# A change to a kernel

A Trainium2 kernel in Tile. Each change is traced through the code before it is run; then its result is given, and at the end why.

## The inputs

From the reference program:

~~~python
kernel_name = 'mk_sandwich_d1_jaxref_r8_2bfc5d'
~~~

The reference program's inputs, by name, type and shape:

~~~text
L0_attn_x: float32 [8, 512, 128]
L0_attn_wq: float32 [1, 128, 128]
L0_attn_wk: float32 [1, 128, 128]
L0_attn_wv: float32 [1, 128, 128]
L0_attn_wo: float32 [1, 128, 128]
L0_ffn_g1: float32 [128]
L0_ffn_g2: float32 [128]
L0_ffn_w_down: float32 [128, 64]
L0_ffn_wq: float32 [64, 64]
L0_ffn_wk: float32 [64, 64]
L0_ffn_wv: float32 [64, 64]
L0_ffn_w_up: float32 [64, 128]
L0_ffn_router_w: float32 [128, 8]
L0_ffn_w1: float32 [8, 128, 256]
L0_ffn_w2: float32 [8, 256, 128]
L0_ffn_w3: float32 [8, 128, 256]
~~~

## The kernel

This version passes the check below.

~~~python
from contextlib import ExitStack
import concourse.bass as bass
import concourse.tile as tile
from concourse import mybir
from concourse.masks import make_identity
from concourse._compat import with_exitstack
F32 = mybir.dt.float32
BF16 = mybir.dt.bfloat16
AF = mybir.ActivationFunctionType
ALU = mybir.AluOpType
AX = mybir.AxisListType
P = 128
EPS = 1e-5
NEG = -1e30
NEG_BF = -(2.0**100)
@with_exitstack
def kernel_body(
    ctx: ExitStack,
    tc: tile.TileContext,
    x: bass.AP,
    a_wq: bass.AP,
    a_wk: bass.AP,
    a_wv: bass.AP,
    a_wo: bass.AP,
    g1: bass.AP,
    g2: bass.AP,
    w_down: bass.AP,
    f_wq: bass.AP,
    f_wk: bass.AP,
    f_wv: bass.AP,
    w_up: bass.AP,
    router_w: bass.AP,
    w1: bass.AP,
    w2: bass.AP,
    w3: bass.AP,
    rope_a: bass.AP,
    rope_f: bass.AP,
    out: bass.AP,
):
    nc = tc.nc
    B, T, D = x.shape
    NT = T // P
    L = w_down.shape[1]
    H, HD, HP = 16, 4, 32
    NG = H // 4
    HR, S9 = 64, 9 * HD
    E, _, F = w1.shape
    FC = F // P
    GB = B // 2
    GT = GB * NT
    const = ctx.enter_context(tc.tile_pool(name="const", bufs=1))
    keep = ctx.enter_context(tc.tile_pool(name="keep", bufs=1))
    work = ctx.enter_context(tc.tile_pool(name="work", bufs=2))
    deep = ctx.enter_context(tc.tile_pool(name="deep", bufs=4))
    stat = ctx.enter_context(tc.tile_pool(name="stat", bufs=2))
    ps2 = ctx.enter_context(tc.tile_pool(name="ps2", bufs=3, space=bass.MemoryType.PSUM))
    ps1 = ctx.enter_context(tc.tile_pool(name="ps1", bufs=1, space=bass.MemoryType.PSUM))
    po1 = ctx.enter_context(tc.tile_pool(name="po1", bufs=1, space=bass.MemoryType.PSUM))
    def wide(name):
        return ps2.tile([P, 2, 512], F32, tag="wide", name=name)
    def bank(name):
        return ps1.tile([P, 512], F32, tag="bank", name=name)
    x_all = keep.tile([P, B * NT, D], F32, name="x_all")
    for b in range(B):
        nc.sync.dma_start(
            out=x_all[:, b * NT : (b + 1) * NT, :],
            in_=x[b].rearrange("(t p) d -> p t d", p=P),
        )
    wqk = const.tile([P, 2, 2, D], F32, name="wqk")
    for i, w in enumerate((a_wq, a_wk)):
        nc.scalar.dma_start(out=wqk[:, i, 0, :], in_=w[0])
        nc.scalar.dma_start(out=wqk[:, i, 1, 0 : D // 2], in_=w[0][:, D // 2 : D])
        nc.scalar.dma_start(out=wqk[:, i, 1, D // 2 : D], in_=w[0][:, 0 : D // 2])
    ropea = const.tile([P, 2, T], F32, name="ropea")
    nc.scalar.dma_start(out=ropea, in_=rope_a)
    wv = const.tile([P, D], F32, name="wv")
    nc.scalar.dma_start(out=wv, in_=a_wv[0])
    wo = const.tile([P, D], F32, name="wo")
    nc.scalar.dma_start(out=wo, in_=a_wo[0])
    wdown = const.tile([P, L], F32, name="wdown")
    nc.gpsimd.dma_start(out=wdown, in_=w_down)
    wqkv = const.tile([L, 3, L], F32, name="wqkv")
    for i, w in enumerate((f_wq, f_wk, f_wv)):
        nc.gpsimd.dma_start(out=wqkv[:, i, :], in_=w)
    wup = const.tile([L, D], F32, name="wup")
    nc.gpsimd.dma_start(out=wup, in_=w_up)
    wr = const.tile([P, E], F32, name="wr")
    nc.gpsimd.dma_start(out=wr, in_=router_w)
    g1c = const.tile([P, 1], F32, name="g1c")
    nc.gpsimd.dma_start(out=g1c, in_=g1.rearrange("(p o) -> p o", o=1))
    g2c = const.tile([P, 1], F32, name="g2c")
    nc.gpsimd.dma_start(out=g2c, in_=g2.rearrange("(p o) -> p o", o=1))
    ropef = const.tile([P, NT, 2, HD], F32, name="ropef")
    nc.gpsimd.dma_start(out=ropef, in_=rope_f.rearrange("(t p) s d -> p t s d", p=P))
    w1s = const.tile([P, E, F], F32, name="w1s")
    w3s = const.tile([P, E, F], F32, name="w3s")
    w2s = const.tile([P, E, FC, D], F32, name="w2s")
    for s in range(2):
        es = slice(s * E // 2, (s + 1) * E // 2)
        nc.sync.dma_start(out=w1s[:, es, :], in_=w1[es].rearrange("e d f -> d e f"))
        nc.sync.dma_start(out=w3s[:, es, :], in_=w3[es].rearrange("e d f -> d e f"))
        nc.sync.dma_start(
            out=w2s[:, es, :, :], in_=w2[es].rearrange("e (c f) d -> f e c d", f=P)
        )
    ident = const.tile([P, P], F32, name="ident")
    make_identity(nc, ident)
    ident_bf = const.tile([P, P], BF16, name="ident_bf")
    nc.vector.tensor_copy(ident_bf, ident)
    def causal(name, dtype, fill, queries_on_partitions):
        m = const.tile([P, P], dtype, name=name)
        nc.gpsimd.memset(m, 0.0)
        sign = 1 if queries_on_partitions else -1
        nc.gpsimd.affine_select(
            out=m,
            in_=m,
            compare_op=ALU.is_ge,
            fill=fill,
            base=0,
            pattern=[[-sign, P]],
            channel_multiplier=sign,
        )
        return m
    mask_a = causal("mask_a", F32, NEG, True)
    mask_q = causal("mask_q", BF16, NEG_BF, True)
    mask_k = causal("mask_k", BF16, NEG_BF, False)
    order = const.tile([P, E], F32, name="order")
    for e in range(E):
        nc.gpsimd.memset(order[:, e : e + 1], float(E - e))
    def ring(name, n, width, dtype, ones):
        pads = []
        for i in range(n):
            pad = keep.tile([P, NT, 4, width], dtype, name=f"{name}{i}")
            nc.gpsimd.memset(pad, 0.0)
            if ones(i) is not None:
                nc.gpsimd.memset(pad[:, :, :, ones(i)], 1.0)
            pads.append(pad)
        return pads
    qpads = ring("qpad", 3, HR, BF16, lambda i: None)
    kpads = ring("kpad", 2, HR, BF16, lambda i: slice(S9, S9 + 3))
    vpads = ring("vpad", NG, HP, F32, lambda i: slice(i * 2 * HD + HD, i * 2 * HD + HD + 1))
    h_all = keep.tile([P, B * NT, D], F32, name="h_all")
    tT_all = keep.tile([P, B, T], F32, name="tT_all")
    gate_all = keep.tile([P, B * NT, E], F32, name="gate_all")
    def root(dst, src):
        sd = stat.tile([P, src.shape[1]], F32, tag="sd", name="sd")
        nc.scalar.activation(sd, src, AF.Sqrt)
        nc.vector.reciprocal(dst, sd)
    def ln_stats(src, n0, tag, n=GT):
        st = stat.tile([P, n, 6], F32, tag="bnst", name=f"bnst_{tag}_{n0}")
        mv = stat.tile([P, n, 2], F32, tag=f"mv_{tag}", name=f"mv_{tag}_{n0}")
        for i in range(n):
            nc.vector.bn_stats(st[:, i, :], src[:, n0 + i, :])
        for i in range(n):
            nc.vector.bn_aggr(mv[:, i, :], st[:, i, :])
        ve = stat.tile([P, n], F32, tag="ve", name=f"ve_{tag}_{n0}")
        nc.vector.tensor_scalar(ve, mv[:, :, 1], EPS, None, ALU.add)
        rstd = stat.tile([P, n], F32, tag=f"rstd_{tag}", name=f"rstd_{tag}_{n0}")
        root(rstd, ve)
        return mv, rstd
    def ln_apply(dst, src, st, i):
        mv, rstd = st
        nc.vector.tensor_scalar(
            dst, src, mv[:, i, 0:1], rstd[:, i : i + 1], ALU.subtract, ALU.mult
        )
    def rms_stats(src, n0, tag):
        ss = stat.tile([P, GT], F32, tag="ss", name=f"ss_{tag}_{n0}")
        for i in range(GT):
            sq = work.tile([P, D], F32, tag="sq", name=f"sq_{tag}_{n0}_{i}", bufs=1)
            nc.scalar.activation(
                sq, src[:, n0 + i, :], AF.Square, accum_out=ss[:, i : i + 1]
            )
        ve = stat.tile([P, GT], F32, tag="ve", name=f"vr_{tag}_{n0}")
        nc.vector.tensor_scalar(ve, ss, 1.0 / D, EPS, ALU.mult, ALU.add)
        rs = stat.tile([P, GT], F32, tag=f"rms_{tag}", name=f"rms_{tag}_{n0}")
        root(rs, ve)
        return rs
    def transposed(src, name, rows=P):
        ps = bank(name)
        for t in range(NT):
            nc.tensor.transpose(ps[:rows, t * P : (t + 1) * P], src[:, t, :], ident)
        return ps
    def attn_front(b, st):
        xn = work.tile([P, NT, D], F32, tag="xn", name=f"xn_{b}")
        for t in range(NT):
            ln_apply(xn[:, t, :], x_all[:, b * NT + t, :], st, (b % GB) * NT + t)
        ps = transposed(xn, f"xnT_ps_{b}")
        xnT = work.tile([P, T], F32, tag="xnT", name=f"xnT_{b}")
        nc.scalar.copy(xnT, ps)
        roped = []
        for i in range(2):
            pq = wide(f"pq_{b}_{i}")
            for s in range(2):
                nc.tensor.matmul(pq[:, s, :], wqk[:, i, s, :], xnT, start=True, stop=True)
            two = deep.tile([P, 2, T], F32, tag="pk", name=f"two_{b}_{i}", bufs=5)
            nc.vector.tensor_tensor(two, pq, ropea, ALU.mult)
            r = work.tile([P, T], F32, tag=f"roped{i}", name=f"roped_{b}_{i}")
            nc.gpsimd.tensor_tensor(r, two[:, 0, :], two[:, 1, :], ALU.add)
            roped.append(r)
        pv = bank(f"pv_{b}")
        for t in range(NT):
            nc.tensor.matmul(
                pv[:, t * P : (t + 1) * P], xnT[:, t * P : (t + 1) * P], wv, start=True, stop=True
            )
        v = work.tile([P, NT, D], F32, tag="v", name=f"v_{b}")
        nc.scalar.copy(v, pv.rearrange("p (t d) -> p t d", d=D))
        return roped[0], roped[1], v
    def attn_back(b, q, k, v):
        probs = []
        sums = work.tile([P, NT], F32, tag="sums", name=f"sums_{b}")
        for half in range(NT // 2):
            sc = wide(f"sc_{b}_{half}")
            for i in range(2):
                t = 2 * half + i
                n = (t + 1) * P
                nc.tensor.matmul(
                    sc[:, i, :n], q[:, t * P : n], k[:, :n], start=True, stop=False
                )
                nc.tensor.matmul(sc[:, i, t * P : n], ident, mask_a, start=False, stop=True)
            for i in range(2):
                t = 2 * half + i
                n = (t + 1) * P
                nmax = deep.tile([P, 1], F32, tag="nmax", name=f"nmax_{b}_{t}")
                nc.vector.tensor_reduce(nmax, sc[:, i, :n], AX.X, ALU.max, negate=True)
                p = deep.tile([P, T], F32, tag="p", name=f"p_{b}_{t}")
                nc.scalar.activation(
                    p[:, :n], sc[:, i, :n], AF.Exp, bias=nmax, accum_out=sums[:, t : t + 1]
                )
                probs.append(p)
        pT = work.tile([P, NT, T], F32, tag="pT", name=f"pT_{b}", bufs=1)
        for t in range(NT):
            ps = bank(f"pT_ps_{b}_{t}")
            for j in range(t + 1):
                nc.tensor.transpose(
                    ps[:, j * P : (j + 1) * P], probs[t][:, j * P : (j + 1) * P], ident
                )
            nc.vector.tensor_copy(
                pT[:, 0 : t + 1, t * P : (t + 1) * P],
                ps.rearrange("p (j c) -> p j c", c=P)[:, 0 : t + 1, :],
            )
        po = bank(f"po_{b}")
        for j in range(NT):
            nc.tensor.matmul(
                po[:, j * P :], v[:, j, :], pT[:, j, j * P :], start=(j == 0), stop=(j == NT - 1)
            )
        oT = work.tile([P, T], F32, tag="oT", name=f"oT_{b}")
        nc.scalar.copy(oT, po)
        rinv = work.tile([P, NT], F32, tag="rinv", name=f"rinv_{b}")
        nc.vector.reciprocal(rinv, sums)
        pr = bank(f"pr_{b}")
        for t in range(NT):
            nc.tensor.matmul(
                pr[:, t * P : (t + 1) * P], oT[:, t * P : (t + 1) * P], wo, start=True, stop=True
            )
        nc.vector.tensor_tensor(
            h_all[:, b * NT : (b + 1) * NT, :],
            pr.rearrange("p (t d) -> p t d", d=D),
            rinv.unsqueeze(2).to_broadcast([P, NT, D]),
            ALU.mult,
        )
    def between(gr):
        n0 = gr * GT
        st = ln_stats(h_all, n0, "r")
        for i in range(GT):
            ln_apply(h_all[:, n0 + i, :], h_all[:, n0 + i, :], st, i)
        for b in range(GB):
            n = slice(n0 + b * NT, n0 + (b + 1) * NT)
            nc.gpsimd.tensor_tensor(x_all[:, n, :], x_all[:, n, :], h_all[:, n, :], ALU.add)
        st = ln_stats(x_all, n0, "h")
        for i in range(GT):
            ln_apply(h_all[:, n0 + i, :], x_all[:, n0 + i, :], st, i)
        return rms_stats(h_all, n0, "h")
    def split(thirds, x, shape, tag, name, bufs):
        a, b, c = thirds
        nc.gpsimd.tensor_copy(a, x)
        r = work.tile(shape, F32, tag=tag, name=name, bufs=bufs)
        nc.gpsimd.tensor_tensor(r, x, a, ALU.subtract)
        yield
        nc.gpsimd.tensor_copy(b, r)
        nc.gpsimd.tensor_tensor(c, r, b, ALU.subtract)
    made = {}
    def ffn_front(b, rs):
        hs = work.tile([P, NT, D], F32, tag="xn", name=f"hs_{b}")
        for t in range(NT):
            i = (b % GB) * NT + t
            nc.vector.tensor_scalar(
                hs[:, t, :], h_all[:, b * NT + t, :], rs[:, i : i + 1], None, ALU.mult
            )
        yield
        ps = transposed(hs, f"hT_ps_{b}")
        hT = work.tile([P, T], F32, tag="xnT", name=f"hT_{b}")
        nc.scalar.activation(hT, ps, AF.Copy, scale=g1c)
        yield
        pc = bank(f"pc_{b}")
        nc.tensor.matmul(pc[:L, :], wdown, hT, start=True, stop=True)
        cT = work.tile([L, T], F32, tag="cT", name=f"cT_{b}")
        nc.scalar.copy(cT, pc[:L, :])
        yield
        pw = wide(f"pqkv_{b}").rearrange("p a (c n) -> p (a c) n", c=2)
        for t in range(NT):
            nc.tensor.matmul(
                pw[:, t, : 3 * L],
                cT[:, t * P : (t + 1) * P],
                wqkv.rearrange("p a n -> p (a n)"),
                start=True,
                stop=True,
            )
        qk = pw[:, :, : 2 * L].rearrange("p t (h d) -> p t h d", d=HD)
        straight = work.tile([P, NT, 2 * H, HD], F32, tag="straight", name=f"straight_{b}", bufs=1)
        nc.vector.tensor_tensor(
            straight,
            qk,
            ropef[:, :, 0, :].unsqueeze(2).to_broadcast([P, NT, 2 * H, HD]),
            ALU.mult,
        )
        crossed = work.tile([P, NT, 2 * H, HD], F32, tag="crossed", name=f"crossed_{b}", bufs=1)
        for i in range(2):
            nc.vector.tensor_tensor(
                crossed[:, :, :, i::2],
                qk[:, :, :, 1 - i :: 2],
                ropef[:, :, 1, i::2].unsqueeze(2).to_broadcast([P, NT, 2 * H, HD // 2]),
                ALU.mult,
            )
        vs = work.tile([P, NT, H, HD], F32, tag="vs", name=f"vs_{b}")
        nc.scalar.copy(vs, pw[:, :, 2 * L : 3 * L].rearrange("p t (h d) -> p t h d", d=HD))
        yield
        rot = straight
        nc.gpsimd.tensor_tensor(rot, straight, crossed, ALU.add)
        yield
        thirds = work.tile([P, NT, 2 * H, 5 * HD], BF16, tag="thirds", name=f"thirds_{b}")
        yield from split(
            [thirds[:, :, :, i * HD : (i + 1) * HD] for i in range(3)],
            rot,
            [P, NT, 2 * H, HD],
            "crossed",
            f"left_{b}",
            1,
        )
        yield
        nc.gpsimd.tensor_copy(
            thirds[:, :, H : 2 * H, 3 * HD : 5 * HD], thirds[:, :, H : 2 * H, 0 : 2 * HD]
        )
        made[b] = thirds, vs
    class Unit:
        def __init__(self, n):
            self.b, self.g = divmod(n, NG)
            self.n = n
            self.name = f"{self.b}_{self.g}"
            self.p = {}
            self.sc = {}
        def rows(self, pad, first, step):
            for r in range(3):
                nc.gpsimd.tensor_copy(
                    pad[:, :, :, r * 3 * HD : (r + 1) * 3 * HD],
                    made[self.b][0][
                        :, :, first + self.g : first + H : NG, r * step : r * step + 3 * HD
                    ],
                )
        def queries(self):
            self.qpad = qpads[self.n % len(qpads)]
            self.rows(self.qpad, 0, 0)
        def keys(self):
            self.kpad = kpads[self.n % len(kpads)]
            self.rows(self.kpad, H, HD)
        def values(self):
            nc.gpsimd.tensor_copy(
                vpads[self.g][:, :, :, self.g * 2 * HD : self.g * 2 * HD + HD],
                made[self.b][1][:, :, self.g :: NG, :],
            )
        def turned(self, pad, tag, engine, bufs):
            ps = ps1.tile([P, 2, T], BF16, tag="bank", name=f"{tag}_{self.name}_ps")
            for pair in range(2):
                for t in range(NT):
                    nc.tensor.transpose(
                        ps[:, pair, t * P : (t + 1) * P],
                        pad[:, t, 2 * pair : 2 * pair + 2, :].rearrange("p h r -> p (h r)"),
                        ident_bf,
                    )
            sb = deep.tile([P, 2, T], BF16, tag=tag, name=f"{tag}_{self.name}", bufs=bufs)
            if engine is nc.scalar:
                nc.scalar.copy(sb, ps)
            else:
                nc.vector.tensor_copy(sb, ps)
            return sb
        def turn_q(self):
            self.qT = self.turned(self.qpad, "qT", nc.vector, 2)
            self.nm = work.tile([P, NT, 4], F32, tag="nm", name=f"nm_{self.name}")
        def turn_k(self):
            self.kT = self.turned(self.kpad, "kT", nc.scalar, 3)
        def turn_m(self):
            self.mT = self.turned(self.qpad, "mT", nc.scalar, 2)
        def rowwise(self, t, pairs):
            n = (t + 1) * P
            sc = self.sc[t, pairs] = wide(f"sm_{self.name}_{t}_{pairs[0]}")
            for c, pair in enumerate(pairs):
                for i in range(2):
                    at = slice(i * HR, i * HR + S9)
                    nc.tensor.matmul(
                        sc[:, i, c * n : (c + 1) * n],
                        self.qT[at, pair, t * P : n],
                        self.kT[at, pair, :n],
                        start=(c == 0),
                        stop=False,
                    )
        def highest(self, t, pairs):
            n, w = (t + 1) * P, len(pairs)
            sc = self.sc.pop((t, pairs))
            for i in range(2):
                nc.tensor.matmul(
                    sc[:, i, : w * n].rearrange("p (c n) -> p c n", n=n)[:, :, t * P : n],
                    ident_bf,
                    mask_q.unsqueeze(1).to_broadcast([P, w, P]),
                    start=False,
                    stop=True,
                )
            nc.vector.tensor_reduce(
                self.nm[:, t, :].rearrange("p (c i) -> p i c", i=2)[:, :, pairs[0] : pairs[0] + w],
                sc[:, :, : w * n].rearrange("p i (c n) -> p i c n", n=n),
                AX.X,
                ALU.max,
                negate=True,
            )
        def lower(self):
            for _ in split(
                [self.qpad[:, :, :, S9 + i] for i in range(3)],
                self.nm,
                [P, NT, 4],
                "nmr",
                f"nmr_{self.name}",
                2,
            ):
                pass
        def columnwise(self, parts):
            sc = self.sc[parts] = wide(f"sT_{self.name}_{parts[0][0]}_{parts[0][1]}")
            c = 0
            for j, pair in parts:
                n = T - j * P
                for i in range(2):
                    at = slice(i * HR, i * HR + S9 + 3)
                    nc.tensor.matmul(
                        sc[:, i, c : c + n],
                        self.kT[at, pair, j * P : (j + 1) * P],
                        self.mT[at, pair, j * P :],
                        start=(c == 0),
                        stop=False,
                    )
                c += n
        def weights(self, parts):
            sc = self.sc.pop(parts)
            p = deep.tile(
                [P, 2, T], F32, tag="pk", name=f"pk_{self.name}_{parts[0][0]}_{parts[0][1]}", bufs=5
            )
            c = 0
            for j, pair in parts:
                last, c = c, c + T - j * P
                self.p[j, pair] = p[:, :, last:c]
            blocks = sc[:, :, : last + P].rearrange("p i (c n) -> p i c n", n=P)
            for i in range(2):
                nc.tensor.matmul(
                    blocks[:, i, :: max(last // P, 1), :],
                    ident_bf,
                    mask_k.unsqueeze(1).to_broadcast([P, len(parts), P]),
                    start=False,
                    stop=True,
                )
            nc.scalar.activation(p[:, :, :c], sc[:, :, :c], AF.Exp, scale=HD**-0.5)
        def weigh(self, j):
            if (self.g, j) == (0, 0):
                made[self.b] += (po1.tile([P, T], F32, tag="po", name=f"po_{self.b}"),)
            po = made[self.b][2]
            for h in range(4):
                nc.tensor.matmul(
                    po[h * HP : (h + 1) * HP, j * P :],
                    vpads[self.g][:, j, h, :],
                    self.p[j, h // 2][:, h % 2, :],
                    start=(self.g == 0 and j == 0),
                    stop=(self.g == NG - 1 and j == 2),
                )
    def ffn_back(b):
        po = made.pop(b)[2]
        oT = work.tile([P, T], F32, tag="oT", name=f"foT_{b}")
        nc.scalar.copy(oT, po)
        yield
        pn = bank(f"pn_{b}")
        for t in range(NT):
            nc.tensor.transpose(pn[:, t * P : (t + 1) * P], oT[:, t * P : (t + 1) * P], ident)
        pn8 = pn.rearrange("p (n d) -> p n d", d=2 * HD)
        rinv = work.tile([P, NT * H], F32, tag="frinv", name=f"frinv_{b}")
        nc.vector.reciprocal(rinv, pn8[:, :, HD])
        o_nat = work.tile([P, NT, L], F32, tag="o_nat", name=f"o_nat_{b}", bufs=1)
        nc.vector.tensor_tensor(
            o_nat.rearrange("p t (h d) -> p (t h) d", d=HD),
            pn8[:, :, 0:HD],
            rinv.unsqueeze(2).to_broadcast([P, NT * H, HD]),
            ALU.mult,
        )
        yield
        yield
        ps = transposed(o_nat, f"onT_ps_{b}", rows=L)
        onT = work.tile([L, T], F32, tag="cT", name=f"onT_{b}")
        nc.scalar.copy(onT, ps[:L, :])
        yield
        pu = bank(f"pu_{b}")
        for t in range(NT):
            nc.tensor.matmul(
                pu[:, t * P : (t + 1) * P], onT[:, t * P : (t + 1) * P], wup, start=True, stop=True
            )
        n = slice(b * NT, (b + 1) * NT)
        nc.vector.tensor_tensor(
            h_all[:, n, :], h_all[:, n, :], pu.rearrange("p (t d) -> p t d", d=D), ALU.add
        )
    def route(gr):
        n0 = gr * GT
        rs = rms_stats(h_all, n0, "t")
        yield
        logits = work.tile([P, GT, E], F32, tag="logits", name=f"logits_{gr}")
        for bb in range(GB):
            b = gr * GB + bb
            ts = work.tile([P, NT, D], F32, tag="xn", name=f"ts_{b}")
            for t in range(NT):
                i = bb * NT + t
                nc.vector.tensor_scalar(
                    ts[:, t, :], h_all[:, n0 + i, :], rs[:, i : i + 1], None, ALU.mult
                )
            yield
            ps = transposed(ts, f"tT_ps_{b}")
            nc.scalar.activation(tT_all[:, b, :], ps, AF.Copy, scale=g2c)
            yield
            pl = bank(f"pl_{b}")
            for t in range(NT):
                nc.tensor.matmul(
                    pl[:, t * E : (t + 1) * E],
                    tT_all[:, b, t * P : (t + 1) * P],
                    wr,
                    start=True,
                    stop=True,
                )
            nc.vector.tensor_copy(
                logits[:, bb * NT : (bb + 1) * NT, :],
                pl[:, : NT * E].rearrange("p (t e) -> p t e", e=E),
            )
            yield
        def tmp(tag):
            return work.tile([P, GT, E], F32, tag=tag, name=f"{tag}_{gr}")
        def one(tag):
            return work.tile([P, GT], F32, tag=tag, name=f"{tag}_{gr}")
        def spread(a):
            return a.unsqueeze(2).to_broadcast([P, GT, E])
        orders = order.unsqueeze(1).to_broadcast([P, GT, E])
        tt, red = nc.vector.tensor_tensor, nc.vector.tensor_reduce
        top = one("top")
        red(top, logits, AX.X, ALU.max)
        tt(logits, logits, spread(top), ALU.subtract)
        probs = tmp("probs")
        nc.scalar.activation(probs, logits, AF.Exp)
        yield
        total = one("total")
        red(total, probs, AX.X, ALU.add)
        rtotal = one("rtotal")
        nc.vector.reciprocal(rtotal, total)
        tt(probs, probs, spread(rtotal), ALU.mult)
        def first_of_largest(src, n):
            m = one(f"m{n}")
            red(m, src, AX.X, ALU.max)
            eq = tmp("eq")
            tt(eq, src, spread(m), ALU.is_equal)
            tt(eq, eq, orders, ALU.mult)
            f = one("f")
            red(f, eq, AX.X, ALU.max)
            oh = tmp(f"oh{n}")
            tt(oh, eq, spread(f), ALU.is_equal)
            return m, oh
        yield
        m1, oh1 = first_of_largest(probs, 1)
        yield
        rest = tmp("rest")
        nc.vector.scalar_tensor_tensor(rest, oh1, -2.0, probs, ALU.mult, ALU.add)
        m2, oh2 = first_of_largest(rest, 2)
        yield
        tt(oh1, oh1, oh2, ALU.add)
        tt(oh1, oh1, probs, ALU.mult)
        tt(m1, m1, m2, ALU.add)
        rm = one("rm")
        nc.vector.reciprocal(rm, m1)
        tt(gate_all[:, n0 : n0 + GT, :], oh1, spread(rm), ALU.mult)
    def experts(b):
        def hidden(e):
            hid = deep.tile([P, FC, T], F32, tag="pk", name=f"hid_{b}_{e}", bufs=5)
            for c in range(FC):
                ph = wide(f"ph_{b}_{e}_{c}")
                for i, w in enumerate((w1s, w3s)):
                    nc.tensor.matmul(
                        ph[:, i, :],
                        w[:, e, c * P : (c + 1) * P],
                        tT_all[:, b, :],
                        start=True,
                        stop=True,
                    )
                sil = deep.tile([P, T], F32, tag="p", name=f"sil_{b}_{e}_{c}")
                nc.scalar.activation(sil, ph[:, 0, :], AF.Silu)
                nc.vector.tensor_tensor(hid[:, c, :], sil, ph[:, 1, :], ALU.mult)
            return hid
        def collect(e, hid):
            py = bank(f"py_{b}_{e}")
            for t in range(NT):
                for c in range(FC):
                    nc.tensor.matmul(
                        py[:, t * P : (t + 1) * P],
                        hid[:, c, t * P : (t + 1) * P],
                        w2s[:, e, c, :],
                        start=(c == 0),
                        stop=(c == FC - 1),
                    )
            for t in range(NT):
                n = b * NT + t
                nc.vector.scalar_tensor_tensor(
                    h_all[:, n, :],
                    py[:, t * P : (t + 1) * P],
                    gate_all[:, n, e : e + 1],
                    h_all[:, n, :],
                    ALU.mult,
                    ALU.add,
                )
        pending = None
        for e in range(E):
            hid = hidden(e)
            if pending is not None:
                collect(*pending)
            pending = (e, hid)
        collect(*pending)
    def finish(b):
        st = ln_stats(h_all, b * NT, "o", NT)
        y = work.tile([P, NT, D], F32, tag="xn", name=f"y_{b}")
        for t in range(NT):
            ln_apply(y[:, t, :], h_all[:, b * NT + t, :], st, t)
        nc.gpsimd.tensor_tensor(y, y, x_all[:, b * NT : (b + 1) * NT, :], ALU.add)
        nc.sync.dma_start(out=out[b].rearrange("(t p) d -> p t d", p=P), in_=y)
    sts = [ln_stats(x_all, 0, "x")]
    roots = []
    front = attn_front(0, sts[0])
    sts.append(ln_stats(x_all, GT, "x"))
    for b in range(B):
        after = attn_front(b + 1, sts[(b + 1) // GB]) if b + 1 < B else None
        attn_back(b, *front)
        front = after
        if b == GB:
            roots.append(between(0))
    for _ in ffn_front(0, roots[0]):
        pass
    roots.append(between(1))
    side, later = [], []
    def aside():
        for tasks in (side, later):
            while tasks:
                try:
                    return next(tasks[0])
                except StopIteration:
                    tasks.pop(0)
    N = B * NG
    units = [Unit(n) for n in range(N)]
    def period(n):
        def of(i):
            return units[i] if 0 <= i < N else None
        before, u, v, w = of(n - 1), of(n), of(n + 1), of(n + 2)
        A, C, AC = (0,), (1,), (0, 1)
        if u and u.g == 2 and u.b + 2 < B:
            side.append(ffn_front(u.b + 2, roots[(u.b + 2) // GB]))
        if v:
            v.rowwise(3, A)
            v.highest(3, A)
        if w:
            w.values()
            w.queries()
        if before:
            before.weigh(1)
            before.weigh(3)
        if u:
            u.turn_m()
        if v:
            v.rowwise(3, C)
            v.highest(3, C)
        if before:
            before.weigh(2)
            if before.g == NG - 1:
                side.insert(0, ffn_back(before.b))
                if before.b == GB - 1:
                    later.append(route(0))
        aside()
        if v:
            v.rowwise(2, A)
        if u:
            u.columnwise(((0, 0),))
            u.weights(((0, 0),))
        if v:
            v.highest(2, A)
        if w:
            w.keys()
        aside()
        if v:
            v.rowwise(2, C)
        if u:
            u.columnwise(((0, 1),))
            u.weights(((0, 1),))
        if v:
            v.highest(2, C)
        if w:
            w.turn_q()
        if v:
            v.rowwise(1, AC)
        if u:
            u.columnwise(((1, 0), (3, 0)))
            u.weights(((1, 0), (3, 0)))
        if v:
            v.highest(1, AC)
        aside()
        if v:
            v.rowwise(0, AC)
        if u:
            u.columnwise(((1, 1), (3, 1)))
            u.weights(((1, 1), (3, 1)))
        if v:
            v.highest(0, AC)
            v.lower()
        if w:
            w.turn_k()
        if u:
            u.columnwise(((2, 0), (2, 1)))
            u.weights(((2, 0), (2, 1)))
            u.weigh(0)
        aside()
    with tc.manual_schedule():
        side.append(ffn_front(1, roots[0]))
        for w in units[:1]:
            w.values()
            w.queries()
            w.keys()
            w.turn_q()
            w.turn_k()
        for n in range(-1, N + 1):
            period(n)
        while side or later:
            aside()
    experts(0)
    for _ in route(1):
        pass
    for b in range(1, B):
        experts(b)
        finish(b - 1)
    finish(B - 1)
_INS = [
    "L0_attn_x",
    "L0_attn_wq",
    "L0_attn_wk",
    "L0_attn_wv",
    "L0_attn_wo",
    "L0_ffn_g1",
    "L0_ffn_g2",
    "L0_ffn_w_down",
    "L0_ffn_wq",
    "L0_ffn_wk",
    "L0_ffn_wv",
    "L0_ffn_w_up",
    "L0_ffn_router_w",
    "L0_ffn_w1",
    "L0_ffn_w2",
    "L0_ffn_w3",
]
_OUTS = [((8, 512, 128), "float32")]
def _tables(length, width, head):
    import numpy as np
    f = np.float32
    pos = np.arange(length, dtype=f)
    half = width // 2
    freq = np.power(f(10000.0), -np.arange(half, dtype=f) / f(half)).astype(f)
    rad = (freq[:, None] * pos[None, :]).astype(f)
    cos, sin = np.cos(rad), np.sin(rad)
    mult = f(width ** (-0.5))
    rope_a = np.stack([np.concatenate([cos, cos]), np.concatenate([-sin, sin])], axis=1) * mult
    inv = (f(1.0) / np.power(f(10000.0), np.arange(0, head, 2, dtype=f) / f(head))).astype(f)
    ang = (pos[:, None] * inv[None, :]).astype(f)
    cos, sin = np.repeat(np.cos(ang), 2, axis=1), np.repeat(np.sin(ang), 2, axis=1)
    sin[:, 0::2] *= -1
    rope_f = np.stack([cos, sin], axis=1)
    return np.ascontiguousarray(rope_a, dtype=f), np.ascontiguousarray(rope_f, dtype=f)
def kernel(**inputs):
    import numpy as _np
    import concourse.bacc as _bacc
    import concourse.tile as _tile
    from concourse import mybir as _mybir
    from concourse.bass_utils import run_bass_kernel_spmd as _run
    nc = _bacc.Bacc("TRN2", target_bir_lowering=False, num_devices=1)
    arrays, args = {}, []
    _, length, width = inputs["L0_attn_x"].shape
    rope_a, rope_f = _tables(length, width, inputs["L0_ffn_wq"].shape[0] // 16)
    given = [(name, inputs[name]) for name in _INS] + [("rope_a", rope_a), ("rope_f", rope_f)]
    for name, value in given:
        a = _np.ascontiguousarray(value)
        arrays[f"in_{name}_dram"] = a
        args.append(nc.dram_tensor(f"in_{name}_dram", a.shape, _mybir.dt.from_np(a.dtype), kind="ExternalInput").ap())
    for i, (shape, dtype) in enumerate(_OUTS):
        dt = _mybir.dt.from_np(_np.dtype(dtype))
        args.append(nc.dram_tensor(f"out_{i}_dram", shape, dt, kind="ExternalOutput").ap())
    with _tile.TileContext(nc) as tc:
        kernel_body(tc, *args)
    r = _run(nc, [arrays], core_ids=[0])
    got = tuple(r.results[0][f"out_{i}_dram"] for i in range(len(_OUTS)))
    return got[0]
~~~

## The check

Each version is built for the chip and then run in the instruction-level simulator with its race detector on. The run must end, and the outputs must be finite and agree with the reference within bounds. A version can fail by a data race, a semaphore race, a deadlock, NaN or inf, wrong values, a read of memory that it has not written, or a refusal by the build. The simulator fills memory that was never written with NaN and refuses most reads of bytes that still belong to an earlier tile. Tile gives a tile its slot at its first write; tiles of one tag take their slots in the order in which the code first writes them, while other ready work may be reordered; a deadlock over slots is found when the kernel is built.

## Change 1, to the kernel above

~~~diff
--- before.py
+++ after.py
@@ -6,6 +6,7 @@
 from concourse._compat import with_exitstack
 F32 = mybir.dt.float32
 BF16 = mybir.dt.bfloat16
+I32 = mybir.dt.int32
 AF = mybir.ActivationFunctionType
 ALU = mybir.AluOpType
 AX = mybir.AxisListType
@@ -141,70 +142,84 @@
     h_all = keep.tile([P, B * NT, D], F32, name="h_all")
     tT_all = keep.tile([P, B, T], F32, name="tT_all")
     gate_all = keep.tile([P, B * NT, E], F32, name="gate_all")
-    def root(dst, src):
-        sd = stat.tile([P, src.shape[1]], F32, tag="sd", name="sd")
-        nc.scalar.activation(sd, src, AF.Sqrt)
-        nc.vector.reciprocal(dst, sd)
-    def ln_stats(src, n0, tag, n=GT):
+    def root(x, tag):
+        ts, tt = nc.vector.tensor_scalar, nc.vector.tensor_tensor
+        n = x.shape[1]
+        y = stat.tile([P, n], F32, tag=f"root_{tag}", name=f"root_{tag}")
+        a = stat.tile([P, n], F32, tag="newton", name=f"newton_{tag}")
+        ts(a.bitcast(I32), x.bitcast(I32), 1, None, ALU.logical_shift_right)
+        ts(y.bitcast(I32), a.bitcast(I32), -1.0, float(0x5F3759DF), ALU.mult, ALU.add)
+        for _ in range(3):
+            tt(a, y, y, ALU.mult)
+            tt(a, a, x, ALU.mult)
+            ts(a, a, -0.5, 1.5, ALU.mult, ALU.add)
+            tt(y, y, a, ALU.mult)
+        return y
+    def moments(src, n0, tag, n=NT):
         st = stat.tile([P, n, 6], F32, tag="bnst", name=f"bnst_{tag}_{n0}")
         mv = stat.tile([P, n, 2], F32, tag=f"mv_{tag}", name=f"mv_{tag}_{n0}")
         for i in range(n):
             nc.vector.bn_stats(st[:, i, :], src[:, n0 + i, :])
         for i in range(n):
             nc.vector.bn_aggr(mv[:, i, :], st[:, i, :])
+        return mv
+    def ln_stats(src, n0, tag, n=NT):
+        mv = moments(src, n0, tag, n)
         ve = stat.tile([P, n], F32, tag="ve", name=f"ve_{tag}_{n0}")
         nc.vector.tensor_scalar(ve, mv[:, :, 1], EPS, None, ALU.add)
-        rstd = stat.tile([P, n], F32, tag=f"rstd_{tag}", name=f"rstd_{tag}_{n0}")
-        root(rstd, ve)
-        return mv, rstd
+        return mv, root(ve, tag)
     def ln_apply(dst, src, st, i):
         mv, rstd = st
         nc.vector.tensor_scalar(
             dst, src, mv[:, i, 0:1], rstd[:, i : i + 1], ALU.subtract, ALU.mult
         )
-    def rms_stats(src, n0, tag):
-        ss = stat.tile([P, GT], F32, tag="ss", name=f"ss_{tag}_{n0}")
-        for i in range(GT):
+    def rms_stats(src, n0, tag, n=NT):
+        ss = stat.tile([P, n], F32, tag="ss", name=f"ss_{tag}_{n0}")
+        for i in range(n):
             sq = work.tile([P, D], F32, tag="sq", name=f"sq_{tag}_{n0}_{i}", bufs=1)
             nc.scalar.activation(
                 sq, src[:, n0 + i, :], AF.Square, accum_out=ss[:, i : i + 1]
             )
-        ve = stat.tile([P, GT], F32, tag="ve", name=f"vr_{tag}_{n0}")
+        ve = stat.tile([P, n], F32, tag="ve", name=f"vr_{tag}_{n0}")
         nc.vector.tensor_scalar(ve, ss, 1.0 / D, EPS, ALU.mult, ALU.add)
-        rs = stat.tile([P, GT], F32, tag=f"rms_{tag}", name=f"rms_{tag}_{n0}")
-        root(rs, ve)
-        return rs
+        return root(ve, tag)
     def transposed(src, name, rows=P):
         ps = bank(name)
         for t in range(NT):
             nc.tensor.transpose(ps[:rows, t * P : (t + 1) * P], src[:, t, :], ident)
         return ps
-    def attn_front(b, st):
+    def attend(b):
+        n0 = b * NT
+        tiles = slice(n0, n0 + NT)
+        st = ln_stats(x_all, n0, "x")
         xn = work.tile([P, NT, D], F32, tag="xn", name=f"xn_{b}")
         for t in range(NT):
-            ln_apply(xn[:, t, :], x_all[:, b * NT + t, :], st, (b % GB) * NT + t)
+            ln_apply(xn[:, t, :], x_all[:, n0 + t, :], st, t)
+        yield
         ps = transposed(xn, f"xnT_ps_{b}")
         xnT = work.tile([P, T], F32, tag="xnT", name=f"xnT_{b}")
         nc.scalar.copy(xnT, ps)
+        yield
         roped = []
         for i in range(2):
             pq = wide(f"pq_{b}_{i}")
             for s in range(2):
                 nc.tensor.matmul(pq[:, s, :], wqk[:, i, s, :], xnT, start=True, stop=True)
-            two = deep.tile([P, 2, T], F32, tag="pk", name=f"two_{b}_{i}", bufs=5)
+            two = work.tile([P, 2, T], F32, tag="two", name=f"two_{b}_{i}", bufs=1)
             nc.vector.tensor_tensor(two, pq, ropea, ALU.mult)
-            r = work.tile([P, T], F32, tag=f"roped{i}", name=f"roped_{b}_{i}")
+            r = work.tile([P, T], F32, tag=f"roped{i}", name=f"roped_{b}_{i}", bufs=1)
             nc.gpsimd.tensor_tensor(r, two[:, 0, :], two[:, 1, :], ALU.add)
             roped.append(r)
+            yield
+        q, k = roped
         pv = bank(f"pv_{b}")
         for t in range(NT):
             nc.tensor.matmul(
                 pv[:, t * P : (t + 1) * P], xnT[:, t * P : (t + 1) * P], wv, start=True, stop=True
             )
-        v = work.tile([P, NT, D], F32, tag="v", name=f"v_{b}")
+        v = work.tile([P, NT, D], F32, tag="v", name=f"v_{b}", bufs=1)
         nc.scalar.copy(v, pv.rearrange("p (t d) -> p t d", d=D))
-        return roped[0], roped[1], v
-    def attn_back(b, q, k, v):
+        yield
         probs = []
         sums = work.tile([P, NT], F32, tag="sums", name=f"sums_{b}")
         for half in range(NT // 2):
@@ -226,6 +241,7 @@
                     p[:, :n], sc[:, i, :n], AF.Exp, bias=nmax, accum_out=sums[:, t : t + 1]
                 )
                 probs.append(p)
+            yield
         pT = work.tile([P, NT, T], F32, tag="pT", name=f"pT_{b}", bufs=1)
         for t in range(NT):
             ps = bank(f"pT_ps_{b}_{t}")
@@ -237,6 +253,7 @@
                 pT[:, 0 : t + 1, t * P : (t + 1) * P],
                 ps.rearrange("p (j c) -> p j c", c=P)[:, 0 : t + 1, :],
             )
+            yield
         po = bank(f"po_{b}")
         for j in range(NT):
             nc.tensor.matmul(
@@ -246,29 +263,48 @@
         nc.scalar.copy(oT, po)
         rinv = work.tile([P, NT], F32, tag="rinv", name=f"rinv_{b}")
         nc.vector.reciprocal(rinv, sums)
+        yield
         pr = bank(f"pr_{b}")
         for t in range(NT):
             nc.tensor.matmul(
                 pr[:, t * P : (t + 1) * P], oT[:, t * P : (t + 1) * P], wo, start=True, stop=True
             )
         nc.vector.tensor_tensor(
-            h_all[:, b * NT : (b + 1) * NT, :],
+            h_all[:, tiles, :],
             pr.rearrange("p (t d) -> p t d", d=D),
             rinv.unsqueeze(2).to_broadcast([P, NT, D]),
             ALU.mult,
         )
-    def between(gr):
-        n0 = gr * GT
+        yield
         st = ln_stats(h_all, n0, "r")
-        for i in range(GT):
+        yield
+        for i in range(NT):
             ln_apply(h_all[:, n0 + i, :], h_all[:, n0 + i, :], st, i)
-        for b in range(GB):
-            n = slice(n0 + b * NT, n0 + (b + 1) * NT)
-            nc.gpsimd.tensor_tensor(x_all[:, n, :], x_all[:, n, :], h_all[:, n, :], ALU.add)
-        st = ln_stats(x_all, n0, "h")
-        for i in range(GT):
-            ln_apply(h_all[:, n0 + i, :], x_all[:, n0 + i, :], st, i)
-        return rms_stats(h_all, n0, "h")
+        nc.gpsimd.tensor_tensor(x_all[:, tiles, :], x_all[:, tiles, :], h_all[:, tiles, :], ALU.add)
+        yield
+        yield
+        mv = moments(x_all, n0, "h")
+        ve = stat.tile([P, 2 * NT], F32, tag="ve2", name=f"ve2_{b}")
+        nc.vector.tensor_scalar(ve[:, :NT], mv[:, :, 1], EPS, None, ALU.add)
+        nc.vector.tensor_scalar(ve[:, NT:], mv[:, :, 1], 1.0 + EPS, EPS**2, ALU.mult, ALU.add)
+        both = root(ve, "h")
+        shift = stat.tile([P, NT], F32, tag="shift", name=f"shift_{b}")
+        nc.vector.scalar_tensor_tensor(
+            shift, mv[:, :, 0], -1.0, both[:, NT:], ALU.mult, ALU.mult
+        )
+        yield
+        hs = work.tile([P, NT, D], F32, tag="xn", name=f"hs_{b}")
+        for t in range(NT):
+            ln_apply(h_all[:, n0 + t, :], x_all[:, n0 + t, :], (mv, both), t)
+            nc.scalar.activation(
+                hs[:, t, :],
+                x_all[:, n0 + t, :],
+                AF.Identity,
+                bias=shift[:, t : t + 1],
+                scale=both[:, NT + t : NT + t + 1],
+            )
+        yield
+        yield from ffn_front(b, hs)
     def split(thirds, x, shape, tag, name, bufs):
         a, b, c = thirds
         nc.gpsimd.tensor_copy(a, x)
@@ -278,14 +314,7 @@
         nc.gpsimd.tensor_copy(b, r)
         nc.gpsimd.tensor_tensor(c, r, b, ALU.subtract)
     made = {}
-    def ffn_front(b, rs):
-        hs = work.tile([P, NT, D], F32, tag="xn", name=f"hs_{b}")
-        for t in range(NT):
-            i = (b % GB) * NT + t
-            nc.vector.tensor_scalar(
-                hs[:, t, :], h_all[:, b * NT + t, :], rs[:, i : i + 1], None, ALU.mult
-            )
-        yield
+    def ffn_front(b, hs):
         ps = transposed(hs, f"hT_ps_{b}")
         hT = work.tile([P, T], F32, tag="xnT", name=f"hT_{b}")
         nc.scalar.activation(hT, ps, AF.Copy, scale=g1c)
@@ -510,7 +539,7 @@
         )
     def route(gr):
         n0 = gr * GT
-        rs = rms_stats(h_all, n0, "t")
+        rs = rms_stats(h_all, n0, "t", GT)
         yield
         logits = work.tile([P, GT, E], F32, tag="logits", name=f"logits_{gr}")
         for bb in range(GB):
@@ -634,19 +663,6 @@
             ln_apply(y[:, t, :], h_all[:, b * NT + t, :], st, t)
         nc.gpsimd.tensor_tensor(y, y, x_all[:, b * NT : (b + 1) * NT, :], ALU.add)
         nc.sync.dma_start(out=out[b].rearrange("(t p) d -> p t d", p=P), in_=y)
-    sts = [ln_stats(x_all, 0, "x")]
-    roots = []
-    front = attn_front(0, sts[0])
-    sts.append(ln_stats(x_all, GT, "x"))
-    for b in range(B):
-        after = attn_front(b + 1, sts[(b + 1) // GB]) if b + 1 < B else None
-        attn_back(b, *front)
-        front = after
-        if b == GB:
-            roots.append(between(0))
-    for _ in ffn_front(0, roots[0]):
-        pass
-    roots.append(between(1))
     side, later = [], []
     def aside():
         for tasks in (side, later):
@@ -662,8 +678,8 @@
             return units[i] if 0 <= i < N else None
         before, u, v, w = of(n - 1), of(n), of(n + 1), of(n + 2)
         A, C, AC = (0,), (1,), (0, 1)
-        if u and u.g == 2 and u.b + 2 < B:
-            side.append(ffn_front(u.b + 2, roots[(u.b + 2) // GB]))
+        if u and u.g == 0 and u.b + 2 < B:
+            side.append(attend(u.b + 2))
         if v:
             v.rowwise(3, A)
             v.highest(3, A)
@@ -673,6 +689,7 @@
         if before:
             before.weigh(1)
             before.weigh(3)
+        aside()
         if u:
             u.turn_m()
         if v:
@@ -704,6 +721,7 @@
             v.highest(2, C)
         if w:
             w.turn_q()
+        aside()
         if v:
             v.rowwise(1, AC)
         if u:
@@ -722,13 +740,20 @@
             v.lower()
         if w:
             w.turn_k()
+        aside()
         if u:
             u.columnwise(((2, 0), (2, 1)))
             u.weights(((2, 0), (2, 1)))
             u.weigh(0)
         aside()
     with tc.manual_schedule():
-        side.append(ffn_front(1, roots[0]))
+        first, second = attend(0), attend(1)
+        for _ in range(3):
+            next(first)
+        while 0 not in made:
+            next(first, None)
+            next(second, None)
+        side.append(second)
         for w in units[:1]:
             w.values()
             w.queries()
~~~

### Trace

1. Hunks, in order.
- `I32` added.
- `root(dst, src)` becomes `root(x, tag)`: a bit-level seed and three Newton rounds on VectorE, stat tags `root_{tag}` and `newton`.
- `moments` is split from `ln_stats`; defaults drop from GT=16 to NT=4. `rms_stats` takes `n`.
- `attn_front`, `attn_back` and `between` merge into generator `attend(b)`. Tag `two` is new with `bufs=1`; `roped0`, `roped1` and `v` go from two slots to one.
- The h statistics give `both` (8 columns) and `shift`; `hs` is made on ScalarE and handed to `ffn_front(b, hs)`.
- `route` passes `GT` explicitly.
- The straight attention loop before the schedule is removed.
- `period` queues `attend(u.b + 2)` at `u.g == 0` and gains `aside()` calls.
- The start of `manual_schedule` steps `attend(0)` and `attend(1)` alternately.

2. `root`: are the operands and numbers sound? `logical_shift_right` works on raw bits, and the Trainium skill's page on DVE scalar operands says logical shifts are exact on the 32-bit lane. The second line, `-1.0, float(0x5F3759DF), ALU.mult, ALU.add` on int32, is computed in fp32, so integers near 2^29 and 2^30 are rounded by tens of units. In a seed whose own error is about 3 percent, that is nothing. Three rounds of `y*(1.5 - 0.5*x*y*y)` take 3e-2 to about 2e-3, then about 5e-6, then fp32 rounding. The input has EPS added, so it is positive. `a` is written before it is read, and `y` is written before the loop. No wrong value here.

3. `both` and `shift`: is the algebra the old one? LN gives h=(x-m)*r with r=1/sqrt(v+e). The mean square of h is v/(v+e), so the rms factor is 1/sqrt(v/(v+e)+e). The product is 1/sqrt(v+e(v+e)) = 1/sqrt(v(1+e)+e^2). The code has `1.0 + EPS, EPS**2`, which matches. `shift` = -m times that, used as bias with `scale=both[:, NT + t ...]`. ACTIVATE computes func(scale*in+bias), so `hs` is right. `ln_apply` uses `both` columns 0 to 3 for `h_all`. Both halves of `ve` are written before `root` reads them.

4. Stage numbering of `attend`, counting code up to each `yield`: 1 xn; 2 xnT; 3 roped0; 4 roped1; 5 v; 6 and 7 the two score halves; 8 to 11 `pT` for t=0..3; 12 po, oT, rinv; 13 pr; 14 r statistics; 15 x_all; 16 empty; 17 both; 18 hs; 19 to 24 inside `ffn_front`; 25 sets `made`.

The start runs `for _ in range(3): next(first)`, then each loop trip runs one stage of `first` followed by one of `second`. Trip 1: first 4, second 1. Trip 3: first 6, second 3. Trip 5: first 8, second 5. Trip 6: first 9, second 6. Trip 22: first 25, second 22. The lag is three stages.

5. Tag `two` with one slot: it is written and read inside one stage (`tensor_tensor(two, pq, ropea...)`, then the GpSimd add), so the other generator never meets it half used. It closes there.

6. `roped0` with one slot: does batch 1 write it while batch 0 still needs it? Batch 1 writes it in trip 3, stage 3. Batch 0 still reads q in stage 7, trip 4: `q[:, t * P : n]` for t=2,3. The write on GpSimd must wait for PE matmuls that the code issues later. With separate engine queues that wait can be met: stage 7 of batch 0 needs PE, VectorE and ScalarE, not that GpSimd add, and `wide` has three slots. Whether `manual_schedule` accepts a slot released by later code is not shown. This alone may or may not stop the build.

7. `v` with one slot: written in stage 5 by `nc.scalar.copy(v, pv...)`, last read in stage 12 by `nc.tensor.matmul(po[:, j * P :], v[:, j, :], pT[:, j, j * P :], ...)`. Batch 1 reaches stage 5 in trip 5; batch 0 reaches stage 12 only in trip 9. So v_1 cannot have its slot until the four po_0 matmuls are done. Can those be reached meanwhile?

The po_0 matmuls read all of `pT`, filled in stages 8 to 11. Each of those stages takes `ps = bank(f"pT_ps_{b}_{t}")`, and `bank` comes from `ps1`, opened with `bufs=1`: one slot.

The order of first writes on tag `bank` around trip 5 is pT_ps_0_0 (first 8), pv_1 (second 5), pT_ps_0_1 (first 9), and later po_0 (first 12). Tiles of one tag are first written in the code's order, so pv_1 takes the one bank before pT_ps_0_1.

pv_1 gives it back only after its reader, the copy to v_1. The chain closes on itself:
- copy to v_1 waits for v_0 to be released, thus for po_0;
- po_0 waits for pT columns t=1..3, thus for pT_ps_0_1;
- pT_ps_0_1 waits for the bank held by pv_1;
- pv_1 waits for the copy to v_1.

8. Can reordering of ready work break the cycle? None of the four members is ready. pv_1 could only be delayed past pT_ps_0_1 by changing the order of first writes in tag `bank`, which the stated order excludes. A second buffer does not exist: `v` has an explicit `bufs=1` in the call, overriding the pool's 2, and `bank` has no override of the pool's 1. The old form kept `v` in two slots, so v_1 could be copied and its bank freed at once. The finding holds on every schedule.

9. Remaining places. `pT`, one slot: batch 0 uses it in stages 8 to 12 while batch 1 first writes it in trip 11, after first's trip 9, so it is free by then. `xn`, two slots: in the start xn_0, xn_1, then hs_0 and hs_1, all in turn. In `period`, only one `attend` advances at a time, except that `side.insert(0, ffn_back(...))` may interrupt it; the start fails before that matters. `finish` passes NT and `route` passes GT, which fit their loops. For space, `two` adds 4 KiB, and the lost second slots of `roped0`, `roped1` and `v` give back 6 KiB.

10. Weighing: the arithmetic stands up and no unwritten read was found. The roped0 wait is a possible stop; the v and bank cycle in trips 5 and 6 is certain and does not depend on the schedule. The forecast is a deadlock over slots, to be found when the kernel is built. The remaining doubt is an earlier refusal of the int32 `tensor_scalar` forms, for which nothing printed gives a ground.

Verdict before the run: it deadlocks (chance of passing: 4 in 100).

### Result

The version deadlocked.

~~~text
DeadlockException: Deadlock detected!
Tile pT_ps_0_1_339 (needed by I-340, InstMatmult from kernel.py::249) is waiting for a slot of tag 'bank' of pool 'ps1' (bufs=1); all of that tag's slots are held by pv_1_332.
Tile v_1_337 (needed by I-338, InstTensorCopy from kernel.py::221) is waiting for a slot of tag 'v' of pool 'work' (bufs=1); all of that tag's slots are held by v_0_278.
If the tiles on a line above must be live at the same time, raise bufs= for their tag or give some of them another tag.
  line 827, in kernel: with _tile.TileContext(nc) as tc:
~~~

## Trying a fix

Step 7 found this: pT_ps_0_1 waits for the bank held by pv_1, and v_1 waits for v_0. The same slip repeats in trip 8, where pT_1 needs pT_0's slot before po_0. A lag of seven stages supplies both releases without more slots.

~~~diff
--- before.py
+++ after.py
@@ -749,5 +749,5 @@
     with tc.manual_schedule():
         first, second = attend(0), attend(1)
-        for _ in range(3):
+        for _ in range(7):
             next(first)
         while 0 not in made:
~~~

Trip 5 now issues po_0 before pv_1, and roped0, roped1 and pT are likewise last read before batch 1 writes them. Batch 0 ends in trip 18 with batch 1 at stage 18. Its seven remaining stages fit the seven asides of period(-1), well before period(2) needs made[1]. No tile grows. The remaining risk is a fault not yet reached: the untested int32 seed or a later slot wait. Chance of passing: 84 in 100.

The patched version passed the check.

The patched version passed, so the int32 seed of `root` and the one-slot tags hold in this check; it was not run on a chip. The patch cures the fault. It gives up four stages of overlap between batches 0 and 1 at the start, where seven is the smallest lag that puts stage 12 before stage 5.

## Why change 1 failed

The deciding rule, stated with the check, is that tiles of one tag are first written in code order; a tile whose reader waits for later code therefore keeps its slot from the tiles that this code needs.

Before the change the next batch's front also ran first in the code, but `v` had two slots from `work`, so `pv` could be emptied. The two batches' `pT` work did not interleave either, because `attn_back` ran whole for one batch before the next.

The message does not show the second cycle, on `pT`. It follows the same rule: `pT_ps_1_0` takes the one `bank` slot in trip 8 and can only be emptied into `pT_1`, which waits for the reads by `po_0`. `po_0`, coded in trip 9, waits for that bank. The larger lag removes both.

On a chip. The build stops while the instructions are being ordered, so no program exists and nothing reaches a chip.

The trace in hindsight. Steps 4 and 7 decided it, and they hold: the stage numbering, and the chain that ends in the printed waits.

Step 9 is false: "batch 1 first writes it in trip 11, after first's trip 9". `second` runs stage k in trip k, so `pT_1` is written in trip 8, before `po_0` in trip 9. That is a second deadlock by the code, though no run showed it alone. In the patched version `po_0` comes in trip 5.

Step 6 left the `roped0` wait open. The message lists only tags `bank` and `v`, so that wait is not among those reported. The int32 doubt of step 10 falls away too: the patched version keeps those lines and passes.

To carry over. When straight code becomes interleaved generators, number the stages of both and, for each tag with too few slots for both, compare the first one's last read with the second one's first write. If the read comes first in the code, the tag is safe. If it comes later, the wait is a deadlock only where the waiting instruction keeps something that the way to that read needs, as the copy to `v_1` keeps the one `bank` slot.
